# A change to a kernel

A Trainium2 kernel in raw Bass. Each change is traced through the code before it is run; then its result is given, and at the end why.

## The inputs

The reference program's inputs, by name, type and shape:

~~~text
x: float32 [4, 256, 256]
fside_BxS2xS2_0: float32 [4, 256, 256]
ctx_1024: float32 [4, 256, 128]
mask_BxS2_bf1: bool [4, 256]
L0_ffn_w1: float32 [704, 256]
L0_ffn_w2: float32 [704, 256]
L0_ffn_w3: float32 [256, 704]
L1_xattn_Wq: float32 [256, 2048]
L1_xattn_Wk: float32 [128, 1024]
L1_xattn_Wv: float32 [128, 1024]
L1_xattn_Wo: float32 [2048, 256]
L1_ffn_router_weight: float32 [8, 256]
L1_ffn_sh_gate: float32 [1024, 256]
L1_ffn_sh_up: float32 [1024, 256]
L1_ffn_sh_down: float32 [256, 1024]
L1_ffn_r_gate: float32 [128, 256]
L1_ffn_r_up: float32 [128, 256]
L1_ffn_r_down: float32 [256, 128]
~~~

## The kernel

This version passes the check below. Parts that the changes do not touch are left out, as marked.

~~~python
from contextlib import ExitStack
import concourse.bass as bass
from concourse import mybir
F32 = mybir.dt.float32
F32R = mybir.dt.float32r
BF16 = mybir.dt.bfloat16
U8 = mybir.dt.uint8
ALU = mybir.AluOpType
ACT = mybir.ActivationFunctionType
AX = mybir.AxisListType
P = 128
NB, T, D = 4, 256, 256
NT, ND = T // P, D // P
I = 128
H, DH = 16, 128
PAIRS = H // 2
BIT = 704
BIT_FULL = BIT // P
BIT_REST = BIT - BIT_FULL * P
BIT_CHUNKS = BIT_FULL + 1
INTER, ROUTED = 1024, 128
FFN = INTER + ROUTED
FFN_CHUNKS = FFN // P
NR = 8
LN_EPS, Q_EPS, BIT_EPS = 1e-5, 1e-6, 1e-8
QMAX = 127.0
MAGIC = 1.5 * 2.0 ** 23
MASKED = 1e30
SCALE = float(DH) ** -0.5
LINKS = 29
# ... lines 31 to 36 stand in the diff
        def sb(name, shape, dt=F32, stack=ctx):
            return stack.enter_context(nc.sbuf_tensor(name, shape, dt))
        def sem(name):
            return ctx.enter_context(nc.semaphore(name))
        bank = {n: ctx.enter_context(nc.psum_tensor("bank_" + n, [P, 512], F32))
                for n in ("qa", "s0", "s1", "pt", "u", "o", "x0", "x1")}
        CHUNK_BANKS = (bank["s0"], bank["s1"], bank["pt"])
        NEXT_BANKS = (bank["x1"], bank["u"], bank["pt"])
        PREP_BANKS = (bank["qa"], bank["o"])
        with ExitStack() as raw:
            wq_raw = sb("wq_raw", [P, H, D], F32, raw)
            wo_raw = sb("wo_raw", [P, H, D], F32, raw)
            gate_raw = sb("gate_raw", [P, ND, FFN], F32, raw)
            up_raw = sb("up_raw", [P, ND, FFN], F32, raw)
            down_raw = sb("down_raw", [P, FFN_CHUNKS, D], F32, raw)
            xn_next = sb("xn_next", [P, H, D], F32, raw)[:, H - (NB - 1) * NT:H, :]
        a_lo = sb("a_lo", [P, H, ND, P], F32R)
        c_lo = sb("c_lo", [P, H, D], F32R)
        gate_lo = sb("gate_lo", [P, ND, FFN], F32R)
        up_lo = sb("up_lo", [P, ND, FFN], F32R)
        down_lo = sb("down_lo", [P, FFN_CHUNKS, D], F32R)
        c_hi = sb("c_hi", [P, H, D], F32R)
        a_hi = sb("a_hi", [P, H, ND, P], F32R)
        gate_hi = sb("gate_hi", [P, ND, FFN], F32R)
        up_hi = sb("up_hi", [P, ND, FFN], F32R)
# ... lines 62 to 72 left out
        mask8 = sb("mask8", [P, T], U8)
# ... lines 74 to 80 left out
        xt_hi = sb("xt_hi", [P, ND, T], F32R)
        xt_lo = sb("xt_lo", [P, ND, T], F32R)
# ... lines 83 to 135 left out
        S = {}
        for n in """consts x0_in x_in mask_in gu_in guT0_in guT_in cx_in w12_in w3_in wk_in wv_in router_in out_done
                    abs_done gamma_mm bit_q12 bit_r3 bit_q3 w12_ready w3_ready
                    prep_mm prep_hi prep_lo ffn_w_hi ffn_w_lo_pool ffn_w_lo_dve router_hi router_lo
# ... lines 140 to 143 left out
                    q_prod q_wscale q_hs q_tanh q_gu q_sigm q_act q_out q_x dve_self
                    bit_mm bit_sig bit_prod bit_hi bit_lo bit_y bit_x
                    ctx_hi ctx_lo mask_row
                    qa_mm qa_h qa_l s_mm s_min s_exp s_inv s_norm t_mm t_h t_l u_mm u_h u_l o_mm
                    att_x route_mm route_d route_sig route_w
                    ffn_mm ffn_sig ffn_prod ffn_hi ffn_lo ffn_lo_last ffn_y shared_x ffn_x""".split():
            S[n] = sem(n)
        for i in range(WQ_LOADS):
            for n in ("wq", "wo"):
                S[f"{n}{i}"] = sem(f"{n}{i}_in")
        for i in range(FFN_UNITS):
            S[f"ffn_w{i}"] = sem(f"ffn_w{i}_in")
        def f32(ap):
            return ap.bitcast(F32)
        def ffn_unit(u, tensors):
            which, half = u // 2, u % 2
            t = tensors[which]
            if which < 2:
                return t[:, half, :]
            n = FFN_CHUNKS * D // 2
            return t[:, :, :].rearrange("p c d -> p (c d)")[:, half * n:(half + 1) * n]
        block = ctx.enter_context(nc.Block())
        @block.sync
        def _(sp):
            def expert_weights(b):
# ... lines 169 to 174 stand in the diff
                sp.dma_start(mask8[:, :], mask_in[b].partition_broadcast(P)).then_inc(S["mask_in"], 16)
            def turned_expert_weights(b, done):
                sp.dma_start(guT[:, b, :, :], guT_in[b].rearrange("(k p) o -> p k o", p=P)).then_inc(S[done], 16)
            def x_rows(dram, b):
                return dram[b].rearrange("(t p) d -> p t d", p=P)
            def store(b):
                sp.wait_ge(S["ffn_x"], b + 1)
                sp.dma_start(x_rows(out, b), x[:, b, :, :]).then_inc(S["out_done"], 16)
            sp.dma_start(x[:, 0, :, :], x_rows(x_in, 0)).then_inc(S["x0_in"], 16)
            turned_expert_weights(0, "guT0_in")
            expert_weights(0)
            def attention_weights(i):
                n = H // WQ_LOADS
                for name, raw, dram in (("wq", wq_raw, wqT_in), ("wo", wo_raw, wo_in)):
                    if i == 0:
                        kv, kv_in = (wkT, wkT_in) if name == "wq" else (wvT, wvT_in)
                        sp.dma_start(kv[:, :, :], kv_in.rearrange("(g p) d -> p g d", p=P)
                                     ).then_inc(S["wk_in" if name == "wq" else "wv_in"], 16)
                    sp.dma_start(raw[:, i * n:(i + 1) * n, :],
                                 dram[i * n * P:(i + 1) * n * P].rearrange("(h p) d -> p h d", p=P)
                                 ).then_inc(S[f"{name}{i}"], 16)
            attention_weights(0)
            for b in range(1, NB):
                sp.dma_start(x[:, b, :, :], x_rows(x_in, b)).then_inc(S["x_in"], 16)
            sp.dma_start(w12_raw[:, :, :], w12T_in.rearrange("(k p) n -> p k n", p=P)).then_inc(S["w12_in"], 16)
            attention_weights(1)
            sp.dma_start(w3_raw[:, 0:BIT_FULL, :], w3T_in[0:BIT_FULL * P].rearrange("(c p) d -> p c d", p=P)
                         ).then_inc(S["w3_in"], 16)
            sp.dma_start(w3_raw[0:BIT_REST, BIT_FULL, :], w3T_in[BIT_FULL * P:BIT]).then_inc(S["w3_in"], 16)
# ... lines 204 to 207 left out
            sp.dma_start(router_raw[:, :, :], routerT_in.rearrange("(k p) n -> p k n", p=P)
                         ).then_inc(S["router_in"], 16)
            for u in range(FFN_UNITS):
# ... lines 211 to 214 left out
                sp.dma_start(ffn_unit(u, RAW), src).then_inc(S[f"ffn_w{u}"], 16)
            with sp.Fori(0, NB - 1) as b:
# ... lines 217 to 219 left out
            sp.wait_ge(S["out_done"], 16 * NB)
        @block.tensor
        def _(pe):
# ... lines 223 to 285 left out
            def q_piece(n, b):
                if n == 0:
                    q_spread(b, 0)
                elif n == 1:
                    q_turn_rounded(b, 0)
                elif n == 2:
                    q_product(b, 0)
                elif n == 3:
                    q_turn_act(b)
                elif n == 4:
                    q_spread(b, 1)
                elif n == 5:
                    q_turn_rounded(b, 1)
                elif n == 6:
                    q_product(b, 1)
            def bit_up(b, c):
# ... lines 302 to 312 left out
                for at, col in sides:
                    for k in range(ND):
                        w = w12[:, k, col:col + P]
                        last = split_mm(dst[:, at:at + T], w, None, xt_hi[:, k, :], xt_lo[:, k, :], first, k == ND - 1)
# ... lines 317 to 344 left out
            def queries(b, h):
                p = h // 2
                if h % 2 == 0 and p >= 1:
                    pe.wait_ge(S["qa_l"], PAIRS * b + p)
                dst = bank["qa"][:, (h % 2) * T:(h % 2 + 1) * T]
                for k in range(ND):
                    last = split_mm(dst, a_hi[:, h, k, :], a_lo[:, h, k, :], xt_hi[:, k, :], xt_lo[:, k, :],
                                    k == 0, k == ND - 1)
                if h % 2 == 1:
                    last.then_inc(S["qa_mm"], 1)
# ... lines 355 to 389 left out
            def attention(b, beside=None):
                for h in range(H):
                    turn_probs(b, h)
                    if h + 4 < H:
                        queries(b, h + 4)
# ... lines 395 to 416 left out
                if c >= 3:
                    pe.wait_ge(S["ffn_prod"], FFN_CHUNKS * b + c - 2)
                dst = CHUNK_BANKS[c % 3]
                first = True
                for at, w_hi, w_lo in ((0, gate_hi, gate_lo), (T, up_hi, up_lo)):
                    for k in range(ND):
                        cols = slice(c * P, (c + 1) * P)
                        last = split_mm(dst[:, at:at + T], w_hi[:, k, cols], w_lo[:, k, cols], yt_hi[:, k, :],
                                        yt_lo[:, k, :], first, k == ND - 1)
                        first = False
                last.then_inc(S["ffn_mm"], 1)
            def ffn_down(b, c):
                pe.wait_ge(S["ffn_hi"], FFN_CHUNKS * b + c + 1)
                routed = c == FFN_CHUNKS - 1
                if routed:
                    pe.wait_ge(S["ffn_lo_last"], b + 1)
                else:
                    pe.wait_ge(S["ffn_lo"], (FFN_CHUNKS - 1) * b + c + 1)
                dst = bank["o"] if routed else bank["u"]
                for t in range(NT):
                    cols = slice(t * P, (t + 1) * P)
                    last = split_mm(dst[:, t * D:(t + 1) * D], act_hi[:, c % 3, cols], act_lo[:, c % 3, cols],
                                    down_hi[:, c, :], down_lo[:, c, :], t == 0 and (c == 0 or routed),
                                    c >= FFN_CHUNKS - 2)
                last.then_inc(S["ffn_y"], 1)
# ... lines 442 to 449 stand in the diff
            def ffn_layer(b, last):
                route(b)
                for c in range(FFN_CHUNKS + 2):
                    if not last and c in (1, 2):
                        pe.wait_ge(S["bit_prod"], BIT_CHUNKS * (b + 1) + 4 + c)
                    if 1 <= c < FFN_CHUNKS:
                        ffn_up(b, c)
                    if c == 2 and not last:
                        pe.wait_ge(S["bit_x"], b + 2)
                    if not last and c == 2:
                        att_turn(b + 1)
                    if c >= 2:
                        ffn_down(b, c - 2)
                    if not last and c == 5:
                        pe.wait_ge(S["lna_hi"], b + 2)
                        pe.wait_ge(S["lna_lo"], b + 2)
                        queries(b + 1, 0)
                        queries(b + 1, 1)
                    if not last and c == 7:
                        pe.wait_ge(S["ffn_prod"], FFN_CHUNKS * b + FFN_CHUNKS - 2)
                        pe.wait_ge(S["ctx_lo"], b + 2)
                        scores(b + 1, 0)
                    if not last and c == 8:
                        pe.wait_ge(S["ffn_prod"], FFN_CHUNKS * b + FFN_CHUNKS - 1)
                        scores(b + 1, 1)
                        queries(b + 1, 2)
                        queries(b + 1, 3)
# ... lines 477 to 523 left out
            q_piece(2, 0)
            prep_unit(4)
            prep_unit(5)
            q_piece(3, 0)
            pe.wait_ge(S["abs_done"], 4)
            pe.matmul(bank["u"][:, 0:4], ones[:, :], gsum[:, :], start=True, stop=True).then_inc(S["gamma_mm"], 1)
            prep_unit(6)
            q_piece(4, 0)
            prep_unit(7)
            q_piece(5, 0)
            q_piece(6, 0)
            prep_unit(8)
            q_turn_next()
            prep_unit(9)
            bit_turn(0)
            prep_unit(10)
            pe.wait_ge(S["w12_ready"], 2)
            def beside_bit(c):
                if c < 3:
                    prep_unit(11 + c)
                if c == 1:
                    pe.wait_ge(S["next_read"], 1)
            bit_layer(0, beside_bit)
            prep_unit(14)
            prep_unit(15)
# ... lines 549 to 560 stand in the diff
        @block.scalar
        def _(act):
            def split_hi(dst, src, done, scale=1.0):
                act.activation(dst, src, ACT.Copy, scale=scale).then_inc(done, 1)
            def ln_hi(b, kind, dst):
                act.wait_ge(S[kind + "_t"], b + 1)
                split_hi(dst[:, :, :].rearrange("p k t -> p (k t)"), bank["x0"][:, :], S[kind + "_hi"])
            def q_tanh(b):
                act.wait_ge(S["q_hs"], b + 1)
                act.activation(qw[:, 0:NT, 0:I], hs[:, :, 0:I], ACT.Tanh, scale=0.5).then_inc(S["q_tanh"], 1)
            def q_bf(b, s):
                act.wait_ge(S["q_turned"], 2 * b + s + 1)
                act.activation(qT[:, 0:2, :].rearrange("p a n -> p (a n)"), bank["x0"][:, :], ACT.Copy,
                               bias=-MAGIC).then_inc(S["q_bf"], 1)
            def q_wscale(b, s):
                act.wait_ge(S["q_prod"], 2 * b + s + 1)
                act.copy(wscale[:, :], bank["x1"][:, 0:D]).then_inc(S["q_wscale"], 1)
            def ctx_split_hi(b):
                act.wait_ge(S["cx_in"], 32 * (b + 1))
                act.copy(cx_hi[:, :, :], cx[:, :, :])
                act.copy(cxT_hi[:, :], cxT[:, :]).then_inc(S["ctx_hi"], 1)
            def queries_hi(b, p):
                act.wait_ge(S["qa_mm"], PAIRS * b + p + 1)
                split_hi(qa_hi[:, p % 2, :], bank["qa"][:, :], S["qa_h"])
            def exps(b, h, between=None):
                act.wait_ge(S["s_min"], H * b + h + 1)
                for t in range(NT):
                    row = prob[:, h % 2, t, :]
                    last = act.activation(row, row, ACT.Exp, scale=-1.0, bias=row_min[:, h % 2, t:t + 1],
                                          accum_out=row_sum[:, h % 2, t:t + 1])
                    if t == 0 and between is not None:
                        between()
                last.then_inc(S["s_exp"], 1)
            def probs_hi(b, h):
                act.wait_ge(S["t_mm"], H * b + h + 1)
                split_hi(pt_hi[:, :, :].rearrange("p s t -> p (s t)"), bank["pt"][:, :], S["t_h"])
            def mix_hi(b, h):
                act.wait_ge(S["u_mm"], H * b + h + 1)
                split_hi(ut_hi[:, :], bank["u"][:, 0:T], S["u_h"])
            MIX_AMID = (11, 12, 13)
            def attention(b, last):
                for h in range(H):
                    if h >= 1 and h - 1 not in MIX_AMID:
                        mix_hi(b, h - 1)
                    if not last and h == 12:
                        q_bf(b + 1, 1)
# ... lines 607 to 612 stand in the diff
                        if h == 5:
                            q_bf(b + 1, 0)
                        if h == 6:
                            q_wscale(b + 1, 0)
                        if h == 12:
                            q_wscale(b + 1, 1)
                    if h + 2 < H:
                        exps(b, h + 2, (lambda: mix_hi(b, h)) if h in MIX_AMID else None)
                    if not last:
                        if h == 6:
                            q_tanh(b + 1)
            def bit_sig(b, c):
                act.wait_ge(S["bit_mm"], BIT_CHUNKS * b + c + 1)
                src = CHUNK_BANKS[c % 3]
                if c < BIT_FULL:
                    act.activation(sig[:, c % 3, :], src[:, 0:T], ACT.Tanh, scale=0.5).then_inc(S["bit_sig"], 1)
                else:
                    act.activation(sig[BIT_REST:P, c % 3, :], src[0:BIT_REST, 0:T], ACT.Tanh, scale=0.5
                                   ).then_inc(S["bit_sig"], 1)
            def bit_high(b, c):
                act.wait_ge(S["bit_prod"], BIT_CHUNKS * b + c + 1)
                rows = P if c < BIT_FULL else BIT_REST
                act.copy(act_hi[0:rows, c % 3, :], act_raw[0:rows, c % 3, :]).then_inc(S["bit_hi"], 1)
            def ffn_high(b, c):
                act.wait_ge(S["ffn_prod"], FFN_CHUNKS * b + c + 1)
# ... lines 638 to 642 left out
            def batch(b, last):
                attention(b, last)
                mix_hi(b, H - 1)
                if not last:
                    for c in range(BIT_CHUNKS):
                        bit_sig(b + 1, c)
                        if c == 4:
                            ln_hi(b, "lnf", yt_hi)
                        bit_high(b + 1, c)
                else:
                    ln_hi(b, "lnf", yt_hi)
                for c in range(FFN_CHUNKS):
                    ffn_sig(b, c)
                    if not last and c == 8:
                        exps(b + 1, 0)
                    ffn_high(b, c)
                    if c == 1:
                        act.wait_ge(S["route_d"], b + 1)
                        act.activation(top_w[:, :, :], top_d[:, :, :], ACT.Tanh, scale=0.5).then_inc(S["route_sig"], 1)
                    if not last:
                        if c == 2:
                            ctx_split_hi(b + 1)
                        if c == 3:
                            ln_hi(b + 1, "lna", xt_hi)
                        if c == 5:
# ... lines 668 to 674 stand in the diff
                       c_hi[:, 2 * (k // 2):2 * (k // 2) + 2, :].rearrange("p h d -> p (h d)"))
                split_hi(dst, PREP_BANKS[k % 2][:, :], S["prep_hi"], scale=-SCALE if k % 2 == 0 else 1.0)
            def ffn_weights_hi(u):
                act.wait_ge(S[f"ffn_w{u}"], 16)
                act.copy(ffn_unit(u, HI), ffn_unit(u, RAW)
                         ).then_inc(S["ffn_w_hi"], 1)
            def magnitudes(w, raw, k):
                act.activation(w, raw, ACT.Abs, accum_out=gsum[0:w.shape[0], k:k + 1]).then_inc(S["abs_done"], 1)
            act.wait_ge(S["consts"], 2)
            prep_hi(0)
            prep_hi(1)
            prep_hi(2)
            prep_hi(3)
            q_bf(0, 0)
            act.wait_ge(S["w12_in"], 16)
            magnitudes(w12[:, :, 0:BIT], w12_raw[:, :, 0:BIT], 0)
            q_wscale(0, 0)
            q_tanh(0)
            magnitudes(w12[:, :, BIT:2 * BIT], w12_raw[:, :, BIT:2 * BIT], 1)
            act.wait_ge(S["w3_in"], 32)
            magnitudes(w3[:, 0:BIT_FULL, :], w3_raw[:, 0:BIT_FULL, :], 2)
            magnitudes(w3[0:BIT_REST, BIT_FULL, :], w3_raw[0:BIT_REST, BIT_FULL, :], 3)
            prep_hi(4)
            prep_hi(5)
            prep_hi(6)
            prep_hi(7)
            q_bf(0, 1)
            q_wscale(0, 1)
            prep_hi(8)
            act.wait_ge(S["bit_q12"], 1)
            for j in range(2):
                act.activation(w12[:, :, j * BIT:(j + 1) * BIT], w12_raw[:, :, j * BIT:(j + 1) * BIT], ACT.Copy,
                               bias=-MAGIC).then_inc(S["w12_ready"], 1)
                if j == 0:
                    prep_hi(9)
            ln_hi(0, "lnb", xt_hi)
            act.wait_ge(S["bit_q3"], 1)
            act.activation(w3[:, 0:BIT_FULL, :], w3_raw[:, 0:BIT_FULL, :], ACT.Copy, scale=0.5, bias=-0.5 * MAGIC
                           ).then_inc(S["w3_ready"], 1)
            act.activation(w3[0:BIT_REST, BIT_FULL, :], w3_raw[0:BIT_REST, BIT_FULL, :], ACT.Copy,
                           scale=0.5, bias=-0.5 * MAGIC).then_inc(S["w3_ready"], 1)
            prep_hi(10)
            act.wait_ge(S["w3_ready"], 2)
            for c in range(BIT_CHUNKS):
                bit_sig(0, c)
# ... lines 720 to 739 stand in the diff
            batch(NB - 1, True)
        @block.gpsimd
        def _(pool):
            def power(b, kind):
                pool.wait_ge(S[kind + "_ve"], b + 1)
                pool.tensor_tensor(ln_rstd[:, :], ln_ve[:, :], half_exp[:, 1, 0, :], ALU.pow
                                   ).then_inc(S[kind + "_pow"], 1)
            def q_roots(b0, b1):
                for sign in range(2):
                    last = pool.tensor_tensor(root0[:, sign, b0:b1, :], ratio0[:, sign, b0:b1, :],
                                              half_exp[:, sign, b0:b1, :], ALU.pow)
                last.then_inc(S["q_roots"], 1)
            def lnq_power(b0, b1):
                pool.wait_ge(S["lnq_ve"], 1 if b0 == 0 else 2)
                pool.tensor_tensor(lnq_rstd[:, b0:b1, :], lnq_rstd[:, b0:b1, :], half_exp[:, 1, b0:b1, :], ALU.pow
                                   ).then_inc(S["lnq_pow"], 1)
            def q_spread_diagonals(b, s):
                if s == 0:
                    pool.wait_ge(S["q_sis"], b + 1)
                    columns = [sis[:, i, k:k + 1] for i in range(2) for k in range(ND)]
                else:
                    pool.wait_ge(S["q_ratio"], b + 1)
                    pool.tensor_tensor(sis[:, :, 0], ratio1[:, :], half_exp[:, :, 0, 0], ALU.pow
                                       ).then_inc(S["q_root"], 1)
                    pool.wait_ge(S["q_root"], b + 1)
# ... lines 765 to 811 left out
            def batch(b, last):
# ... lines 813 to 841 left out
                if not last:
                    for c in range(2, BIT_CHUNKS):
                        bit_low(b + 1, c)
                    power(b + 1, "lna")
# ... lines 846 to 864 left out
            q_gate_up(0)
            q_act(0)
            lnq_power(1, NB)
            pool.wait_ge(S["lnq_pow"], 2)
            pool.wait_ge(S["x_in"], 16 * (NB - 1))
            pool.nop(nofuse=True)
            for b in range(1, NB):
                for t in range(NT):
                    last = pool.tensor_scalar(xn_next[:, (b - 1) * NT + t, :], x[:, b, t, :], lnq_mv[:, b, t, 0:1],
                                              lnq_rstd[:, b, t:t + 1], ALU.subtract, ALU.mult)
                if b == 1:
                    q_spread_diagonals(0, 1)
                if b == 2:
                    q_round(0, 1, 0)
                    q_round(0, 1, 1)
                    q_scale_diagonals(0, 1)
            last.then_inc(S["next_xn"], 1)
            q_residual(0)
            power(0, "lnb")
            def ffn_weights_lo(u):
                pool.wait_ge(S["ffn_w_hi"], u + 1)
                pool.tensor_tensor(ffn_unit(u, LO), ffn_unit(u, RAW), f32(ffn_unit(u, HI)), ALU.subtract
                                   ).then_inc(S["ffn_w_lo_pool"], 1)
            for c in range(BIT_CHUNKS):
                bit_low(0, c)
# ... lines 890 to 898 stand in the diff
        @block.vector
        def _(dve):
            links = {"base": 0, "n": 0}
            def link(ins):
                links["n"] += 1
                ins.then_inc(S["dve_self"], 1)
                dve.wait_ge(S["dve_self"], links["base"] + links["n"])
            def hold():
                dve.nop(nofuse=True)
            def ln_stats_of(b, kind):
                if kind == "lnb":
                    dve.wait_ge(S["q_x"], b + 1)
                hold()
                for t in range(NT):
                    last = dve.bn_stats(ln_stats[:, t, :], x[:, b, t, :])
                link(last)
                hold()
                for t in range(NT):
                    last = dve.bn_aggr(ln_mv[:, t, :], ln_stats[:, t, :])
                link(last)
                dve.tensor_scalar(ln_ve[:, :], ln_mv[:, :, 1], LN_EPS, None, ALU.add).then_inc(S[kind + "_ve"], 1)
            def ln_apply(b, kind):
                dve.wait_ge(S[kind + "_pow"], b + 1)
                for t in range(NT):
                    last = dve.tensor_scalar(xn[:, t, :], x[:, b, t, :], ln_mv[:, t, 0:1], ln_rstd[:, t:t + 1],
                                             ALU.subtract, ALU.mult)
                last.then_inc(S[kind + "_xn"], 1)
            def ln_lo(b, kind, hi, lo):
                dve.wait_ge(S[kind + "_hi"], b + 1)
                dve.tensor_tensor(lo[:, :, :].rearrange("p k t -> p (k t)"), bank["x0"][:, :],
                                  f32(hi[:, :, :].rearrange("p k t -> p (k t)")), ALU.subtract
                                  ).then_inc(S[kind + "_lo"], 1)
# ... lines 931 to 1036 left out
            def ctx_split_lo(b):
                dve.wait_ge(S["ctx_hi"], b + 1)
                dve.tensor_tensor(cx_lo[:, :, :], cx[:, :, :], f32(cx_hi[:, :, :]), ALU.subtract)
                dve.tensor_tensor(cxT_lo[:, :], cxT[:, :], f32(cxT_hi[:, :]), ALU.subtract).then_inc(S["ctx_lo"], 1)
            def mask_row(b):
                dve.wait_ge(S["mask_in"], 16 * (b + 1))
                dve.tensor_reduce(valid_b[:, :], mask8[:, :], AX.X, ALU.max)
                dve.tensor_scalar(masked[:, :], mask8[:, :], -MASKED, MASKED, ALU.mult, ALU.add
                                  ).then_inc(S["mask_row"], 1)
            def queries_lo(b, p):
                dve.wait_ge(S["qa_h"], PAIRS * b + p + 1)
                dve.tensor_tensor(qa_lo[:, p % 2, :], bank["qa"][:, :], f32(qa_hi[:, p % 2, :]), ALU.subtract
                                  ).then_inc(S["qa_l"], 1)
            def row_minima(b, h):
                if h == 0:
                    dve.wait_ge(S["mask_row"], b + 1)
                dve.wait_ge(S["s_mm"], H * b + h + 1)
                hold()
                src = bank["s0"] if h % 2 == 0 else bank["s1"]
                for t in range(NT):
                    last = dve.tensor_tensor_reduce(out=prob[:, h % 2, t, :], in0=src[:, t * T:(t + 1) * T],
                                                    in1=masked[:, :], scale=1.0, scalar=3.0e38, op0=ALU.add,
                                                    op1=ALU.min, accum_out=row_min[:, h % 2, t:t + 1])
                last.then_inc(S["s_min"], 1)
            def row_inverses(b, h):
                dve.wait_ge(S["s_exp"], H * b + h + 1)
                dve.reciprocal(row_inv[:, h % 2, :], row_sum[:, h % 2, :]).then_inc(S["s_inv"], 1)
            def probs_lo(b, h):
                dve.wait_ge(S["t_h"], H * b + h + 1)
                dve.tensor_tensor(pt_lo[:, :, :].rearrange("p s t -> p (s t)"), bank["pt"][:, :],
                                  f32(pt_hi[:, :, :].rearrange("p s t -> p (s t)")), ALU.subtract
                                  ).then_inc(S["t_l"], 1)
            def mix_lo(b, h):
                dve.wait_ge(S["u_h"], H * b + h + 1)
                dve.tensor_tensor(ut_lo[:, :], bank["u"][:, 0:T], f32(ut_hi[:, :]), ALU.subtract
                                  ).then_inc(S["u_l"], 1)
            def attention(b, before, beside):
                for h in range(H):
# ... lines 1075 to 1083 stand in the diff
                        queries_lo(b, (h + 3) // 2)
                    beside(h)
            def ffn_act(b, c):
                n = FFN_CHUNKS * b + c + 1
                dve.wait_ge(S["ffn_sig"], n)
                src, r = CHUNK_BANKS[c % 3], c % 3
                link(dve.scalar_tensor_tensor(out=sig[:, r, :], in0=sig[:, r, :], scalar=1.0, in1=src[:, 0:T],
                                              op0=ALU.add, op1=ALU.mult))
                dve.scalar_tensor_tensor(out=act_raw[:, r, :], in0=sig[:, r, :], scalar=0.5, in1=src[:, T:2 * T],
                                         op0=ALU.mult, op1=ALU.mult).then_inc(S["ffn_prod"], 1)
            def route_top(b):
                dve.wait_ge(S["route_mm"], b + 1)
                hold()
                for t in range(NT):
                    last = dve.max(top8[:, t, :], bank["x1"][:, t * NR:(t + 1) * NR])
                link(last)
                dve.tensor_tensor(top_d[:, :, 0:1], top8[:, :, 0:1], top8[:, :, 1:2], ALU.subtract)
                dve.tensor_tensor(top_d[:, :, 1:2], top8[:, :, 1:2], top8[:, :, 0:1], ALU.subtract
                                  ).then_inc(S["route_d"], 1)
            def route_sum(b):
# ... lines 1104 to 1112 stand in the diff
                    last = dve.scalar_tensor_tensor(out=x[:, b, t, :], in0=bank["o"][:, t * D:(t + 1) * D],
                                                    scalar=comb[:, t:t + 1], in1=x[:, b, t, :],
                                                    op0=ALU.mult, op1=ALU.add)
                last.then_inc(S["ffn_x"], 1)
            def batch(b, last):
                nxt = b + 1
                def beside(h):
                    if last:
                        return
                    if h == 0:
                        lnq_apply(nxt, xn).then_inc(S["lnq_xn"], 1)
                    elif h == 1:
                        q_scaled_w(nxt, 0)
                    elif h == 2:
                        q_scaled_x(nxt, 0)
                        q_rowmax(nxt, 0, slice(2, 4))
                    elif h == 3:
                        q_rowmax(nxt, 0, slice(0, 2))
                        q_scales(nxt, 0)
                    elif h == 4:
                        q_ctx_amax(nxt)
                    elif h == 5:
                        q_bf_w(nxt)
                    elif h == 6:
                        q_dequant(nxt, 0).then_inc(S["q_hs"], 1)
                    elif h == 8:
                        q_ratio1(nxt)
                    elif h == 10:
# ... lines 1141 to 1144 left out
                    elif h == 12:
                        q_dequant(nxt, 1).then_inc(S["q_out"], 1)
                    elif h == 13:
                        ln_stats_of(nxt, "lnb")
                    elif h == 14:
                        ln_apply(nxt, "lnb")
                    elif h == 15:
                        ln_lo(nxt, "lnb", xt_hi, xt_lo)
                def before(h):
# ... lines 1154 to 1157 left out
                    elif h == 7:
# ... lines 1159 to 1175 left out
                ln_lo(b, "lnf", yt_hi, yt_lo)
                if not last:
                    bit_act(nxt, 5)
                    bit_residual(nxt)
                    ln_stats_of(nxt, "lna")
                ffn_act(b, 0)
                if not last:
                    ln_apply(nxt, "lna")
                route_top(b)
                for c in range(1, FFN_CHUNKS):
                    ffn_act(b, c)
                    if c == 2:
                        route_sum(b)
                    if not last:
                        if c == 3:
                            ln_lo(nxt, "lna", xt_hi, xt_lo)
                            ctx_split_lo(nxt)
                        if c == 4:
                            mask_row(nxt)
                        if c == 5:
                            queries_lo(nxt, 0)
                        if c == 7:
                            row_minima(nxt, 0)
                if not last:
                    row_inverses(nxt, 0)
                dve.wait_ge(S["ffn_hi"], FFN_CHUNKS * (b + 1))
# ... lines 1202 to 1211 stand in the diff
                lo, hi = ((t[:, 2 * p:2 * p + 2, :, :].rearrange("p h s c -> p (h s c)") for t in (a_lo, a_hi))
                          if k % 2 == 0 else
                          (t[:, 2 * p:2 * p + 2, :].rearrange("p h d -> p (h d)") for t in (c_lo, c_hi)))
                dve.scalar_tensor_tensor(out=lo, in0=PREP_BANKS[k % 2][:, :], scalar=-SCALE if k % 2 == 0 else 1.0,
                                         in1=f32(hi), op0=ALU.mult, op1=ALU.subtract).then_inc(S["prep_lo"], 1)
            def ternary_scales():
                dve.wait_ge(S["gamma_mm"], 1)
                link(dve.tensor_scalar(gam[:, :], bank["u"][:, 0:4], 1.0 / (BIT * D), None, ALU.mult))
                link(dve.tensor_tensor(gam[:, 2:3], gam[:, 2:3], gam[:, 3:4], ALU.add))
                link(dve.tensor_scalar(gam[:, 0:3], gam[:, 0:3], BIT_EPS, None, ALU.add))
                link(dve.reciprocal(gam[:, 0:3], gam[:, 0:3]))
            def ternary(part):
                lo, hi = MAGIC - 1.0, MAGIC + 1.0
                if part == 0:
                    for j in range(2):
                        w = w12_raw[:, :, j * BIT:(j + 1) * BIT]
                        last = dve.tensor_scalar(w, w, gam[:, j:j + 1], MAGIC, ALU.mult, ALU.add)
                    link(last)
                elif part == 1:
                    dve.tensor_scalar(w12_raw[:, :, :], w12_raw[:, :, :], hi, lo, ALU.min, ALU.max
                                      ).then_inc(S["bit_q12"], 1)
                else:
                    main, rest = w3_raw[:, 0:BIT_FULL, :], w3_raw[0:BIT_REST, BIT_FULL, :]
                    dve.tensor_scalar(main, main, gam[:, 2:3], MAGIC, ALU.mult, ALU.add)
                    link(dve.tensor_scalar(rest, rest, gam[0:BIT_REST, 2:3], MAGIC, ALU.mult, ALU.add))
# ... lines 1237 to 1274 left out
            q_dequant(0, 1).then_inc(S["q_out"], 1)
            ln_stats_of(0, "lnb")
            prep_lo(8)
            ln_apply(0, "lnb")
            ternary(2)
            ln_lo(0, "lnb", xt_hi, xt_lo)
            prep_lo(9)
            dve.wait_ge(S["next_turned"], 1)
            for b in range(1, NB):
                last = q_amax0_x(b, NEXT_BANKS[b - 1])
            last.then_inc(S["next_read"], 1)
            prep_lo(10)
            def ffn_weights_lo(u):
                dve.wait_ge(S["ffn_w_hi"], u + 1)
                dve.tensor_tensor(ffn_unit(u, LO), ffn_unit(u, RAW), f32(ffn_unit(u, HI)), ALU.subtract
                                  ).then_inc(S["ffn_w_lo_dve"], 1)
            for c in range(BIT_CHUNKS):
                bit_act(0, c)
                if c < 3:
                    prep_lo(11 + c)
                elif c < 5:
                    if c == 3:
                        dve.wait_ge(S["guT_in"], 16 * (NB - 1))
                    q_amax0_w(c - 2)
            bit_residual(0)
            ln_stats_of(0, "lna")
# ... lines 1301 to 1320 stand in the diff
            with dve.Fori(0, NB - 1) as b:
                links["base"], links["n"] = b * LINKS + start, 0
                batch(b, False)
                assert links["n"] == LINKS, links["n"]
            links["base"], links["n"] = start + (NB - 1) * LINKS, 0
            batch(NB - 1, True)
def kernel(**inputs):
    import numpy as np
    import concourse.bacc as bacc
    from concourse.bass_utils import run_bass_kernel_spmd
    def t(a):
        return np.ascontiguousarray(np.swapaxes(np.asarray(a), -1, -2))
    w1T, w2T = t(inputs["L0_ffn_w1"]), t(inputs["L0_ffn_w2"])
    full = BIT_FULL * P
    layout = {
        "x": inputs["x"],
        "gu": inputs["fside_BxS2xS2_0"],
        "guT": t(inputs["fside_BxS2xS2_0"]),
        "ctx": inputs["ctx_1024"],
        "ctxT": t(inputs["ctx_1024"]),
        "mask": np.asarray(inputs["mask_BxS2_bf1"]).view(np.uint8),
        "w12T": np.concatenate([w1T, w2T[:, full:], w2T[:, :full]], axis=1),
        "w3T": t(inputs["L0_ffn_w3"]),
        "wqT": t(inputs["L1_xattn_Wq"]),
        "wkT": t(inputs["L1_xattn_Wk"]),
# ... lines 1346 to 1362 left out
~~~

## The check

Each version is built for the chip and then run in the instruction-level simulator with its race detector on. The run must end, and the outputs must be finite and agree with the reference within bounds. A version can fail by a data race, a semaphore race, a deadlock, NaN or inf, wrong values, a read of memory that it has not written, or a refusal by the build. The simulator fills memory that was never written with NaN and refuses most reads of bytes that still belong to an earlier tile. The race detector takes semaphore waits and drains, with what follows from them, as order. Queue order serves between TensorE's matmuls and transposes, except in the row-tile case below; on another engine it does not order a compute instruction's write after an earlier compute instruction's read, whatever the distance. It also counts as data races, when nothing orders them, two engines on one PSUM bank and 32-partition quadrant, reads included; two matmuls from different row tiles of one tiling mode into one bank and quadrant; and two Pool instructions in which different Q7 cores both read or both write the same 16 partitions, the cores being counted from each operand's start partition. A wait on an engine's compute instruction covers its earlier compute instructions. Most reads of SBUF or PSUM bytes last written under another tensor's name are refused, padding included.

## Change 1, to the kernel above

~~~diff
--- before.py
+++ after.py
@@ -31,6 +31,7 @@
 ATT_UNITS = 2 * PAIRS
 WQ_LOADS = 4
 FFN_UNITS = 6
+FFN_LO_POOL, FFN_LO_DVE = (1, 3), (0, 2, 4, 5)
 def build(nc, x_in, gu_in, guT_in, ctx_in, ctxT_in, mask_in, w12T_in, w3T_in, wqT_in, wkT_in,
           wvT_in, wo_in, routerT_in, gateT_in, upT_in, downT_in, out):
     with ExitStack() as ctx:
@@ -169,6 +170,7 @@
                 if not (isinstance(b, int) and b == 0):
                     sp.wait_ge(S["q_rounded"], 2 * b)
                     sp.wait_ge(S["ctx_lo"], b)
+                    sp.wait_ge(S["mask_row"], b)
                 sp.dma_start(gu[:, :, :], gu_in[b].rearrange("(o p) d -> p o d", p=P)).then_inc(S["gu_in"], 16)
                 sp.dma_start(cx[:, :, :], ctx_in[b].rearrange("(o p) d -> p o d", p=P)).then_inc(S["cx_in"], 16)
                 sp.dma_start(cxT[:, :], ctxT_in[b]).then_inc(S["cx_in"], 16)
@@ -442,8 +444,8 @@
             def ffn_begin(b, last=False):
                 pe.wait_ge(S["lnf_hi"], b + 1)
                 pe.wait_ge(S["lnf_lo"], b + 1)
-                pe.wait_ge(S["ffn_w_lo_pool"], FFN_UNITS // 2)
-                pe.wait_ge(S["ffn_w_lo_dve"], FFN_UNITS // 2)
+                pe.wait_ge(S["ffn_w_lo_pool"], len(FFN_LO_POOL))
+                pe.wait_ge(S["ffn_w_lo_dve"], len(FFN_LO_DVE))
                 if not last:
                     pe.wait_ge(S["bit_prod"], BIT_CHUNKS * (b + 1) + 4)
                 ffn_up(b, 0)
@@ -549,12 +551,14 @@
             att_turn(0)
             pe.wait_ge(S["lna_hi"], 1)
             pe.wait_ge(S["lna_lo"], 1)
-            for h in range(4):
-                queries(0, h)
+            queries(0, 0)
+            queries(0, 1)
             pe.wait_ge(S["ctx_hi"], 1)
             pe.wait_ge(S["ctx_lo"], 1)
             scores(0, 0)
             scores(0, 1)
+            queries(0, 2)
+            queries(0, 3)
             with pe.Fori(0, NB - 1) as b:
                 batch(b, False)
             batch(NB - 1, True)
@@ -607,6 +611,8 @@
                     if not last and h == 15:
                         ln_hi(b + 1, "lnb", xt_hi)
                     probs_hi(b, h)
+                    if h == 0:
+                        exps(b, 1)
                     if h % 2 == 1 and h + 3 < H:
                         queries_hi(b, (h + 3) // 2)
                     if not last:
@@ -668,7 +674,6 @@
                             queries_hi(b + 1, 0)
                 if not last:
                     queries_hi(b + 1, 1)
-                    exps(b + 1, 1)
             def prep_hi(k):
                 act.wait_ge(S["prep_mm"], k + 1)
                 dst = (a_hi[:, 2 * (k // 2):2 * (k // 2) + 2, :, :].rearrange("p h s c -> p (h s c)") if k % 2 == 0 else
@@ -720,20 +725,19 @@
                 bit_high(0, c)
                 if c < 3:
                     prep_hi(11 + c)
-                elif c < 5:
-                    ffn_weights_hi(c - 3)
             prep_hi(14)
             prep_hi(15)
+            ctx_split_hi(0)
+            ln_hi(0, "lna", xt_hi)
             act.wait_ge(S["router_in"], 16)
             act.copy(router_hi[:, :, :], router_raw[:, :, :]).then_inc(S["router_hi"], 1)
-            ctx_split_hi(0)
-            ffn_weights_hi(2)
-            ln_hi(0, "lna", xt_hi)
+            for u in range(3):
+                ffn_weights_hi(u)
             queries_hi(0, 0)
+            ffn_weights_hi(3)
+            exps(0, 0)
             queries_hi(0, 1)
-            exps(0, 0)
-            exps(0, 1)
-            for u in range(3, FFN_UNITS):
+            for u in range(4, FFN_UNITS):
                 ffn_weights_hi(u)
             with act.Fori(0, NB - 1) as b:
                 batch(b, False)
@@ -890,9 +894,9 @@
             power(0, "lna")
             pool.wait_ge(S["q_ratio0"], 2)
             q_roots(1, NB)
+            for u in FFN_LO_POOL:
+                ffn_weights_lo(u)
             normalise(0, 0)
-            for u in range(0, FFN_UNITS // 2):
-                ffn_weights_lo(u)
             with pool.Fori(0, NB - 1) as b:
                 batch(b, False)
             batch(NB - 1, True)
@@ -1075,9 +1079,11 @@
                     before(h)
                     if h >= 1:
                         mix_lo(b, h - 1)
-                    if h + 1 < H:
+                    if 1 <= h < H - 1:
                         row_inverses(b, h + 1)
                     probs_lo(b, h)
+                    if h == 0:
+                        row_inverses(b, 1)
                     if h + 2 < H:
                         row_minima(b, h + 2)
                     if h % 2 == 1 and h + 3 < H:
@@ -1104,9 +1110,10 @@
                 dve.wait_ge(S["route_sig"], b + 1)
                 link(dve.tensor_scalar(top_w[:, :, :], top_w[:, :, :], 0.5, 0.5, ALU.mult, ALU.add))
                 link(dve.tensor_tensor(comb[:, :], top_w[:, :, 0], top_w[:, :, 1], ALU.add))
-            def ffn_residual(b):
+            def shared_residual(b):
                 dve.wait_ge(S["ffn_y"], FFN_CHUNKS * b + FFN_CHUNKS - 1)
                 add_bank(b, "u", "shared_x")
+            def routed_residual(b):
                 dve.wait_ge(S["ffn_y"], FFN_CHUNKS * (b + 1))
                 dve.wait_ge(S["shared_x"], b + 1)
                 for t in range(NT):
@@ -1202,10 +1209,12 @@
                 r = (FFN_CHUNKS - 1) % 3
                 dve.tensor_tensor(act_lo[:, r, :], act_raw[:, r, :], f32(act_hi[:, r, :]), ALU.subtract
                                   ).then_inc(S["ffn_lo_last"], 1)
+                shared_residual(b)
                 if not last:
                     queries_lo(nxt, 1)
+                routed_residual(b)
+                if not last:
                     row_minima(nxt, 1)
-                ffn_residual(b)
             def prep_lo(k):
                 dve.wait_ge(S["prep_hi"], k + 1)
                 p = k // 2
@@ -1301,20 +1310,21 @@
             prep_lo(14)
             ln_apply(0, "lna")
             prep_lo(15)
+            ln_lo(0, "lna", xt_hi, xt_lo)
+            ctx_split_lo(0)
             link(q_amax0_w(3))
             q_ratio0(1, NB)
             mask_row(0)
-            ctx_split_lo(0)
+            ffn_weights_lo(0)
+            queries_lo(0, 0)
             dve.wait_ge(S["router_hi"], 1)
             dve.tensor_tensor(router_lo[:, :, :], router_raw[:, :, :], f32(router_hi[:, :, :]), ALU.subtract
                               ).then_inc(S["router_lo"], 1)
-            ln_lo(0, "lna", xt_hi, xt_lo)
-            queries_lo(0, 0)
+            row_minima(0, 0)
+            row_inverses(0, 0)
             queries_lo(0, 1)
-            row_minima(0, 0)
             row_minima(0, 1)
-            row_inverses(0, 0)
-            for u in range(FFN_UNITS // 2, FFN_UNITS):
+            for u in FFN_LO_DVE[1:]:
                 ffn_weights_lo(u)
             dve.wait_ge(S["q_roots"], 2)
             start = links["n"]
~~~

### Trace

1. The hunks in order.
- Constants: `FFN_LO_POOL, FFN_LO_DVE = (1, 3), (0, 2, 4, 5)`.
- SP: `expert_weights` gains `wait_ge(S["mask_row"], b)`, which guards `mask8`.
- PE `ffn_begin`: the counts for `ffn_w_lo_pool` and `ffn_w_lo_dve` become 2 and 4.
- PE prologue: `queries(0, 2)` and `queries(0, 3)` move after the two scores (bank qa).
- ACT attention: `exps(b, 1)` moves from the previous batch's tail to h = 0, after `probs_hi(b, 0)`.
- ACT prologue: context split, lna split, router, FFN hi units, `queries_hi` and `exps(0, 0)` are reordered.
- Pool: units 1 and 3 come before `normalise(0, 0)`.
- DVE attention: `row_inverses(b, 1)` moves after `probs_lo(b, 0)`.
- DVE: `ffn_residual` is split in two; the tail becomes shared, `queries_lo`, routed, `row_minima`.
- DVE prologue is reordered and takes units 0, 2, 4, 5.

2. FFN units. ACT still issues hi units 0, 1, 2, 3, 4, 5 in that order, so `ffn_w_hi` reaching u+1 means unit u is done. Pool waits for 2 and 4; DVE waits for 1, 3, 5, 6. The increments are 2 on `ffn_w_lo_pool` and 4 on `ffn_w_lo_dve`, which are exactly the counts in `ffn_begin`. No unit is missed or done twice.

3. Does the new sharing break the overlay? The raw stack closes before `a_lo`, so `gate_lo`, `up_lo`, `down_lo` are declared in the same order and sizes as the raw tensors: in place, unit by unit. Unit 1 is `t[:, 1, :]` of gate and unit 3 is the same half of up; the halves are disjoint, and 9·256/2 = 1152 elements split down evenly. Each unit's raw is read by ACT before lo overwrites it, by the wait on `ffn_w_hi`. Pool and DVE never meet in one unit, and all operands lie in SBUF, so Pool can reach them.

4. Prologue waits, run by hand.
- ACT: `ctx_split_hi(0)` needs only `cx_in`; `ln_hi(0, "lna")` needs `lna_t`; then router and units 0 to 2; `queries_hi(0, 0)` needs `qa_mm` 1.
- PE: `lna_hi` 1 and `lna_lo` 1, then queries 0 and 1 give `qa_mm` 1; it waits `ctx_hi` and `ctx_lo`, both produced ahead of the query splits.
- DVE: `ln_lo`, `ctx_split_lo`, `ffn_weights_lo(0)` with `ffn_w_hi` 1, then `queries_lo(0, 0)` with `qa_h` 1. Nothing earlier on ACT needs a later DVE step.
- PE then runs the scores (body left out), and `queries(0, 2)` waits `qa_l >= 1`, already given.
- ACT: unit 3, then `exps(0, 0)` waits `s_min` 1; DVE's `row_minima(0, 0)` comes after `router_lo`, whose `router_hi` ACT produced earlier. `row_inverses(0, 0)` gets `s_exp` 1, and `queries_lo(0, 1)` gets `qa_h` 2 from the following ACT step.
No cycle appears. Pool's unit 3 needs `ffn_w_hi` 4, reached before `exps(0, 0)`, so `normalise(0, 0)` is only delayed.

5. Can bank qa be written while read? It was a prep bank; `prep_lo(14)` and `prep_lo(15)` precede `ln_lo` on DVE, and the prep hi steps precede `ln_hi` on ACT, so PE's two lna waits cover both. The second pair writes qa after `qa_l` 1, which follows `qa_h` 1. That closes both readers.

6. `mask8`. The prologue now raises `ctx_lo` to 1 before `mask_row(0)` has read `mask8`, so the old wait alone would let batch 1's DMA overwrite it. The added wait at b = 1 is for `mask_row` 1, which fires on the second mask8 reader, and a wait on an engine's compute instruction covers its earlier compute instructions. For b = 2 it needs 2, raised by `mask_row(1)` at c = 4 of the first batch; for b = 3 it needs 3. These never depend on the load they guard.

7. `exps(b, 1)` and `row_inverses(b, 1)`. Could h = 0 lock up? `normalise(b, 0)` needs `s_inv` H·b+1, from the preceding batch's tail or the prologue. PE turns head 0, ACT does `probs_hi`, then `exps(b, 1)` with `s_min` H·b+2, already issued by DVE's tail. DVE does `probs_lo(b, 0)`, then waits `s_exp` H·b+2. Only then is head 1 normalised. Pool's batch and `turn_probs` are left out; the printed dependencies are acyclic.

8. Counts and buffers there. `s_exp` still rises in head order 0, 1, 2, and each head gets one: h = 0 issues heads 1 and 2, the loop heads 3 to 15. DVE's `row_inverses` runs 1 at h = 0, then h+1 = 2..15 for h = 1..14; head 0 is in the tail. `row_minima(b, 2)` rewrites `prob[:, 0]` and `row_min[:, 0]` only after `t_h` of head 0 and `s_exp` 2, so PE's read and ACT's bias read are finished. `row_minima(b, 3)` reuses slot 1 after `row_inverses(b, 1)` saw exps finish and after `probs_lo(b, 1)`. For `exps(b, 1)`, writing `row_sum[:, 1]` comes after `s_min`, which covers `row_inverses(b-1, 15)`.

9. The DVE tail. `shared_residual` waits `ffn_y` 9b+8, given at c = 9 on PE by the last matmul into u; routed waits 9b+9 and `shared_x` b+1, so the in-place x writes are ordered. Does PE need something held behind these? At c = 8, `scores(b+1, 1)` and the queries need `ffn_prod` 9b+8 and `qa_l` 8(b+1)+1, given by DVE chunk 7 and at c = 5. c = 9 and 10 need `ffn_hi`, `ffn_lo` and `ffn_lo_last`, the last raised just before the shared residual. ACT's `queries_hi(b+1, 1)` needs `qa_mm` from c = 8. No cycle. Both residuals move earlier relative to `row_minima(nxt, 1)`, so a later guard on u or o cannot be weakened by them.

10. Bank s1 at the tail: chunk 7 is its last FFN user, and `scores(b+1, 1)` waits its product. `row_minima` then waits `s_mm`. `comb` was linked in `route_sum`, and the number of `link` calls is unchanged, so `LINKS` = 29 still holds.

11. Moved `ln_lo(0, "lna")` and `ctx_split_lo(0)` wait their own hi semaphores; `router_lo` waits `router_hi`. Values are unchanged.

12. Weighing: no printed line gives a fault. The riskiest new access is the reload of `mask8`, closed by `sp.wait_ge(S["mask_row"], b)`. The late `exps(b, 1)` is next, closed by the `s_exp` and `t_h` waits. What remains is in Pool's batch and the scores, left out. The forecast is a pass.

Verdict before the run: it passes the check (chance of passing: 87 in 100).

### Result

The version passed the check.

## Why change 1 passed

A near version failed with a data race:

~~~text
RaceCondition: Single-core race (core 0)
WRITE(mask8) without proper synchronization with prior op READ(mask8) which is DVE instruction #120, but this WRITE is only synchronized with DVE instructions through #112. The current op is SDMA packets on HWDGE queue of SP (qSPDynamicHW) engines 0,1,2,3,4,5,6,7,8,9,10,11,12,13,14,15 (#35 on engine 0).
[cut]
~~~

From that version to this one:

~~~diff
--- before.py
+++ after.py
@@ -171,4 +171,5 @@
                     sp.wait_ge(S["q_rounded"], 2 * b)
                     sp.wait_ge(S["ctx_lo"], b)
+                    sp.wait_ge(S["mask_row"], b)
                 sp.dma_start(gu[:, :, :], gu_in[b].rearrange("(o p) d -> p o d", p=P)).then_inc(S["gu_in"], 16)
                 sp.dma_start(cx[:, :, :], ctx_in[b].rearrange("(o p) d -> p o d", p=P)).then_inc(S["cx_in"], 16)
~~~

The easiest place to break is `mask8`, which one SP DMA reloads for every batch. In the earlier passing kernel the DVE prologue ran `mask_row(0)` before `ctx_split_lo(0)`. The SP wait on `ctx_lo` at b = 1 therefore also covered both `mask8` readers, since a wait on an engine's compute instruction covers its earlier compute instructions.

The change moves `ctx_split_lo(0)` ahead of `mask_row(0)`, so `ctx_lo` can reach 1 with `mask8` unread. `sp.wait_ge(S["mask_row"], b)` restores the order: `mask_row` is incremented by the second reader, `dve.tensor_scalar(masked...)`, and so covers the `tensor_reduce` before it.

The near version lacks only that line. Its message says the DMA's write of `mask8` was synchronised with DVE through #112, while the read is #120. Likely #112 is the `ctx_lo` instruction and #120 a reader in `mask_row(0)`; the message names neither. The rule comes from the check: semaphore waits and drains, with what follows from them, count as order.

From b = 2 the old wait alone would not cover the readers either, as the batch runs `ctx_split_lo(nxt)` at c = 3 and `mask_row(nxt)` at c = 4. There the earlier kernel was likely held by `store`'s `ffn_x` wait on SP, in loop lines left out.

The trace in hindsight. The forecast was right. Step 6 decided it: it found both the lost cover and the added wait, as the near run confirms. One false detail, in step 7: `s_min` H·b+2 "already issued by DVE's tail" does not hold for b = 0, where `row_minima(0, 1)` in the prologue supplies it; the conclusion stands. The other counts hold on recount: 2 and 4 units, `ffn_y` 9b+8, `qa_l` 8(b+1)+1. Steps 4, 7 and 9 rest partly on the left-out scores and Pool batch; the pass settles their doubts about a cycle for the simulator. A chip was not run.

To carry over. When a producer is moved ahead of another reader on the same engine, check every DMA reload that was guarded only by that producer's semaphore: for each buffer it overwrites the last reader must be covered, for instance by a wait on a semaphore raised by that reader, or by a later compute instruction of that reader's engine.
